# Row-id broadcast for the later one-hot lookups moved from TensorE and ScalarE to DMAs through a DRAM scratch tensor

A Trainium2 kernel in raw Bass, reviewed for correctness before it was run.

## The reference

~~~python
import numpy as np
import jax
import jax.numpy as jnp
def _softmax(x, axis=-1):
    return jax.nn.softmax(x, axis=axis)
def _gelu(x):
    return jax.nn.gelu(x, approximate=True)
def _silu(x):
    return jax.nn.silu(x)
def _sigmoid(x):
    return jax.nn.sigmoid(x)
def _layernorm(x, axis=-1, eps=1e-05):
    m = jnp.mean(x, axis=axis, keepdims=True)
    v = jnp.var(x, axis=axis, keepdims=True)
    return (x - m) / jnp.sqrt(v + eps)
def _scatter_add(tgt, idx, src, axis=0):
    return tgt.at[idx].add(src)
def _segment_sum(src, seg, n):
    return jax.ops.segment_sum(src, seg, n)
kernel_name = 'mk_dlrm_tower_d1_rec_r8_892607'
def setup_inputs(seed: int=0):
    np.random.seed(seed)
    _w = jnp.asarray
    def _rec_inputs():
        import jax
        import jax.numpy as jnp
        _tk = jax.random.key(seed)
        ids = jnp.stack([jax.random.randint(jax.random.fold_in(_tk, 200 + f), (512,), 0, v, jnp.int32) for f, v in enumerate([1000, 1250, 12500, 1250, 12500, 1000, 125000, 1000, 12500, 1250, 12500, 1000, 1250, 1250, 1250, 1250, 1250, 12500, 1000, 1250, 1000, 1250, 1000, 1000, 1000, 1000])], axis=1)
        tbl_0 = 0.05 * jax.random.normal(jax.random.fold_in(_tk, 500 + 0), (1000, 128), jnp.float32)
        tbl_1 = 0.05 * jax.random.normal(jax.random.fold_in(_tk, 500 + 1), (1250, 128), jnp.float32)
        tbl_2 = 0.05 * jax.random.normal(jax.random.fold_in(_tk, 500 + 2), (12500, 128), jnp.float32)
        tbl_3 = 0.05 * jax.random.normal(jax.random.fold_in(_tk, 500 + 3), (1250, 128), jnp.float32)
        tbl_4 = 0.05 * jax.random.normal(jax.random.fold_in(_tk, 500 + 4), (12500, 128), jnp.float32)
        tbl_5 = 0.05 * jax.random.normal(jax.random.fold_in(_tk, 500 + 5), (1000, 128), jnp.float32)
        tbl_6 = 0.05 * jax.random.normal(jax.random.fold_in(_tk, 500 + 6), (125000, 128), jnp.float32)
        tbl_7 = 0.05 * jax.random.normal(jax.random.fold_in(_tk, 500 + 7), (1000, 128), jnp.float32)
        tbl_8 = 0.05 * jax.random.normal(jax.random.fold_in(_tk, 500 + 8), (12500, 128), jnp.float32)
        tbl_9 = 0.05 * jax.random.normal(jax.random.fold_in(_tk, 500 + 9), (1250, 128), jnp.float32)
        tbl_10 = 0.05 * jax.random.normal(jax.random.fold_in(_tk, 500 + 10), (12500, 128), jnp.float32)
        tbl_11 = 0.05 * jax.random.normal(jax.random.fold_in(_tk, 500 + 11), (1000, 128), jnp.float32)
        tbl_12 = 0.05 * jax.random.normal(jax.random.fold_in(_tk, 500 + 12), (1250, 128), jnp.float32)
        tbl_13 = 0.05 * jax.random.normal(jax.random.fold_in(_tk, 500 + 13), (1250, 128), jnp.float32)
        tbl_14 = 0.05 * jax.random.normal(jax.random.fold_in(_tk, 500 + 14), (1250, 128), jnp.float32)
        tbl_15 = 0.05 * jax.random.normal(jax.random.fold_in(_tk, 500 + 15), (1250, 128), jnp.float32)
        tbl_16 = 0.05 * jax.random.normal(jax.random.fold_in(_tk, 500 + 16), (1250, 128), jnp.float32)
        tbl_17 = 0.05 * jax.random.normal(jax.random.fold_in(_tk, 500 + 17), (12500, 128), jnp.float32)
        tbl_18 = 0.05 * jax.random.normal(jax.random.fold_in(_tk, 500 + 18), (1000, 128), jnp.float32)
        tbl_19 = 0.05 * jax.random.normal(jax.random.fold_in(_tk, 500 + 19), (1250, 128), jnp.float32)
        tbl_20 = 0.05 * jax.random.normal(jax.random.fold_in(_tk, 500 + 20), (1000, 128), jnp.float32)
        tbl_21 = 0.05 * jax.random.normal(jax.random.fold_in(_tk, 500 + 21), (1250, 128), jnp.float32)
        tbl_22 = 0.05 * jax.random.normal(jax.random.fold_in(_tk, 500 + 22), (1000, 128), jnp.float32)
        tbl_23 = 0.05 * jax.random.normal(jax.random.fold_in(_tk, 500 + 23), (1000, 128), jnp.float32)
        tbl_24 = 0.05 * jax.random.normal(jax.random.fold_in(_tk, 500 + 24), (1000, 128), jnp.float32)
        tbl_25 = 0.05 * jax.random.normal(jax.random.fold_in(_tk, 500 + 25), (1000, 128), jnp.float32)
        _rk = jax.random.fold_in(_tk, 7)
        r_dense_features = -0.000520686 + 1.00062 * jax.random.normal(jax.random.fold_in(_rk, 101), (512, 128), jnp.float32)
        W_top1 = 0.0405887 * jax.random.normal(jax.random.fold_in(_tk, 801), (607, 512), jnp.float32)
        W_top2 = 0.0441942 * jax.random.normal(jax.random.fold_in(_tk, 802), (512, 256), jnp.float32)
        W_top3 = 0.0625 * jax.random.normal(jax.random.fold_in(_tk, 803), (256, 1), jnp.float32)
        b_top1 = jnp.zeros((512,), jnp.float32)
        b_top2 = jnp.zeros((256,), jnp.float32)
        return (r_dense_features, ids, tbl_0, tbl_1, tbl_2, tbl_3, tbl_4, tbl_5, tbl_6, tbl_7, tbl_8, tbl_9, tbl_10, tbl_11, tbl_12, tbl_13, tbl_14, tbl_15, tbl_16, tbl_17, tbl_18, tbl_19, tbl_20, tbl_21, tbl_22, tbl_23, tbl_24, tbl_25, W_top1, b_top1, W_top2, b_top2, W_top3)
    r_dense_features, ids, tbl_0, tbl_1, tbl_2, tbl_3, tbl_4, tbl_5, tbl_6, tbl_7, tbl_8, tbl_9, tbl_10, tbl_11, tbl_12, tbl_13, tbl_14, tbl_15, tbl_16, tbl_17, tbl_18, tbl_19, tbl_20, tbl_21, tbl_22, tbl_23, tbl_24, tbl_25, W_top1, b_top1, W_top2, b_top2, W_top3 = _rec_inputs()
    def _L0_rec_setup():
        import jax, jax.numpy as jnp
        import numpy as np
        NUM_SPARSE = 26
        EMBED_DIM = 128
        BATCH = 2048
        key = jax.random.key(seed)
        k1, k2 = jax.random.split(key)
        dense_features = jax.random.normal(k1, (BATCH, EMBED_DIM), dtype=jnp.float32)
        sparse_features = jax.random.normal(k2, (BATCH, NUM_SPARSE, EMBED_DIM), dtype=jnp.float32)
        return {'dense_features': dense_features, 'sparse_features': sparse_features}
    _L0_rec_all = _L0_rec_setup()
    _L0_rec_in = {k: v for k, v in _L0_rec_all.items() if k in ()}
    del _L0_rec_all
    return {'r_dense_features': r_dense_features, 'ids': ids, 'tbl_0': tbl_0, 'tbl_1': tbl_1, 'tbl_2': tbl_2, 'tbl_3': tbl_3, 'tbl_4': tbl_4, 'tbl_5': tbl_5, 'tbl_6': tbl_6, 'tbl_7': tbl_7, 'tbl_8': tbl_8, 'tbl_9': tbl_9, 'tbl_10': tbl_10, 'tbl_11': tbl_11, 'tbl_12': tbl_12, 'tbl_13': tbl_13, 'tbl_14': tbl_14, 'tbl_15': tbl_15, 'tbl_16': tbl_16, 'tbl_17': tbl_17, 'tbl_18': tbl_18, 'tbl_19': tbl_19, 'tbl_20': tbl_20, 'tbl_21': tbl_21, 'tbl_22': tbl_22, 'tbl_23': tbl_23, 'tbl_24': tbl_24, 'tbl_25': tbl_25, 'W_top1': W_top1, 'b_top1': b_top1, 'W_top2': W_top2, 'b_top2': b_top2, 'W_top3': W_top3}
def reference(r_dense_features, ids, tbl_0, tbl_1, tbl_2, tbl_3, tbl_4, tbl_5, tbl_6, tbl_7, tbl_8, tbl_9, tbl_10, tbl_11, tbl_12, tbl_13, tbl_14, tbl_15, tbl_16, tbl_17, tbl_18, tbl_19, tbl_20, tbl_21, tbl_22, tbl_23, tbl_24, tbl_25, W_top1, b_top1, W_top2, b_top2, W_top3):
    import jax
    import jax.numpy as jnp
    def _L0_rec_ref(dense_features, sparse_features):
        import jax, jax.numpy as jnp
        import numpy as np
        NUM_SPARSE = 26
        EMBED_DIM = 128
        BATCH = 2048
        F = NUM_SPARSE + 1
        combined = jnp.concatenate([dense_features[:, None, :], sparse_features], axis=1)
        interactions = jnp.einsum('bfd,bgd->bfg', combined, combined)
        iu, ju = jnp.triu_indices(F, k=1)
        interactions_flat = interactions[:, iu, ju]
        return jnp.concatenate([dense_features, interactions_flat], axis=1)
    e = jnp.stack([tbl_0[ids[:, 0]], tbl_1[ids[:, 1]], tbl_2[ids[:, 2]], tbl_3[ids[:, 3]], tbl_4[ids[:, 4]], tbl_5[ids[:, 5]], tbl_6[ids[:, 6]], tbl_7[ids[:, 7]], tbl_8[ids[:, 8]], tbl_9[ids[:, 9]], tbl_10[ids[:, 10]], tbl_11[ids[:, 11]], tbl_12[ids[:, 12]], tbl_13[ids[:, 13]], tbl_14[ids[:, 14]], tbl_15[ids[:, 15]], tbl_16[ids[:, 16]], tbl_17[ids[:, 17]], tbl_18[ids[:, 18]], tbl_19[ids[:, 19]], tbl_20[ids[:, 20]], tbl_21[ids[:, 21]], tbl_22[ids[:, 22]], tbl_23[ids[:, 23]], tbl_24[ids[:, 24]], tbl_25[ids[:, 25]]], axis=1)
    z = _L0_rec_ref(r_dense_features, e)
    z = z.reshape(z.shape[0], -1)
    h = jnp.concatenate([z, r_dense_features], axis=1)
    h = jnp.maximum(h @ W_top1 + b_top1, 0.0)
    h = jnp.maximum(h @ W_top2 + b_top2, 0.0)
    y = h @ W_top3
    return y
_drawn_inputs = setup_inputs
def setup_inputs(seed=0):
    import zlib
    import numpy as np
    out = dict(_drawn_inputs(seed))
    spreads = {'b_top1': (0.0, 0.1), 'b_top2': (0.0, 0.1)}
    factors = {}
    for name, (base, spread) in spreads.items():
        noise = np.random.default_rng([zlib.crc32(name.encode()), seed]).standard_normal(out[name].shape)
        drawn = base * np.exp(spread * noise) if base else spread * noise
        out[name] = jnp.asarray(drawn.astype(out[name].dtype))
    for name, factor in factors.items():
        out[name] = (out[name] * factor).astype(out[name].dtype)
    return out
~~~

## The kernel before

This version passed the check below.

~~~python
import concourse.bass as bass
from concourse import mybir
from contextlib import ExitStack
fp32 = mybir.dt.float32
fp32r = mybir.dt.float32r
int32 = mybir.dt.int32
ALU = mybir.AluOpType
ACT = mybir.ActivationFunctionType
P = 128
D = 128
TABLES = 26
F = TABLES + 1
TILES = 4
BATCH = TILES * P
ONE_HOT = [18, 20, 22, 23, 24, 25, 0]
ROWS = 1000
CH = 8
CD = CH - 1
RP = ROWS // CH
GATHER = [i for i in range(TABLES) if i not in ONE_HOT]
NG = len(GATHER)
GROUPS = [(2, 1, 4), (6, 1, 4), (10, 1, 4), (14, 1, 4), (18, 2, 3)]
GROUP_AT = [sum(n for _, _, n in GROUPS[:g]) for g in range(len(GROUPS))]
assert [f + s * i for f, s, n in GROUPS for i in range(n)] == [i + 1 for i in GATHER]
Q = 32
SPG = 4
GB = 7
GROUPS_PER_ROUND = 8
ROUNDS = P // (SPG * GROUPS_PER_ROUND)
ROW_BUFS = 3
BETWEEN = [(1, 0, 0, 0, 2, 1, 0), (0, 0, 1, 1, 1, 1, 1), (0, 0, 1, 1, 1, 1, 1), (0,) * 7]
N1, N2 = 512, 256
C1, C2 = N1 // P, N2 // P
PAIRS = F * (F - 1) // 2
PAIR_LOADS = sum((f % GB > 0) + (-(-f // GB) < SPG) for f in range(F - 1))
def pair_row(f, g):
    return D + f * F - f * (f + 1) // 2 + g - f - 1
def load_pairs(sp, f, w_pairs, w_top1, loaded):
    k, g0 = divmod(f, GB)
    loads = 0
    if g0:
        n = min(GB, F - 1 - GB * k) - g0
        r = pair_row(f, f + 1)
        sp.dma_start(w_pairs[Q * k + f:Q * k + f + 1, g0:g0 + n, :],
                     w_top1[r:r + n, :].rearrange("(o g) n -> o g n", o=1)).then_inc(loaded, 16)
        k += 1
        loads += 1
    if k < SPG:
        r = pair_row(f, 1 + GB * k)
        sp.dma_start(w_pairs[Q * k + f:P:Q, :, :],
                     w_top1[r:r + GB * (SPG - k), :].rearrange("(k g) n -> k g n", g=GB)).then_inc(loaded, 16)
        loads += 1
    return loads
def dlrm_tower(nc, A, out):
    ctx = ExitStack()
    with ctx:
        def sb(name, shape, dt=fp32):
            return ctx.enter_context(nc.sbuf_tensor(name, shape, dt))
        def sem(name):
            return ctx.enter_context(nc.semaphore(name))
        ids = sb("ids_i", [P, TILES * TABLES], int32)
        ids_f = sb("ids_f", [P, TILES * TABLES])
        ids_T = sb("ids_T", [TABLES, BATCH], fp32r)
        ident = sb("ident", [P, P])
        ident_r = sb("ident_r", [TABLES, TABLES], fp32r)
        row_of = sb("row_of", [P, CH])
        zero = sb("zero", [P, 1])
        one = sb("one", [P, 1])
        minus_row = sb("minus_row", [P, 1])
        far = sb("far", [RP, BATCH])
        dense = sb("dense", [P, TILES, D])
        dense_T = sb("dense_T", [D, TILES, P])
        rows = sb("rows", [P, NG, ROW_BUFS, D])
        feat = sb("feat", [D, TILES, P, Q])
        RAWS, SPLITS = 3, 2
        HALF = CH * D // 2
        table = sb("table", [RP, RAWS, CH * D])
        table_hi = sb("table_hi", [RP, SPLITS, CH * D], fp32r)
        table_lo = sb("table_lo", [RP, SPLITS, CH * D], fp32r)
        ids_all = sb("ids_all", [P, SPLITS, BATCH])
        one_hot = sb("one_hot", [RP, SPLITS, CH, BATCH], fp32r)
        pairs = sb("pairs", [P, GB, TILES, SPG, P // SPG])
        w_pairs = sb("w_pairs", [P, GB, N1])
        w_dense = sb("w_dense", [P, 2, N1])
        w2 = sb("w2", [P, C1, N2])
        rows8 = sb("rows8", [C1 + 2 * C2, P])
        cols8 = sb("cols8", [P, C1 + 2 * C2])
        h1 = sb("h1", [P, C1, P])
        h2 = sb("h2", [P, C2, P])
        y = sb("y", [P, TILES])
        ps_gram = ctx.enter_context(nc.psum_tensor("ps_gram", [P, 2, GROUPS_PER_ROUND, P], fp32))
        ps_x = [ctx.enter_context(nc.psum_tensor(f"ps_x{b}", [P, 512], fp32)) for b in range(2)]
        ps_l = [ctx.enter_context(nc.psum_tensor(f"ps_l{b}", [P, 512], fp32)) for b in range(2)]
        s_ids = sem("s_ids")
        s_small = sem("s_small")
        s_dense = sem("s_dense")
        s_w1 = sem("s_w1")
        s_wd = sem("s_wd")
        s_w2 = sem("s_w2")
        s_first = sem("s_first")
        s_raw = [sem(f"s_raw{b}") for b in range(RAWS)]
        s_rows = [[sem(f"s_rows{t}_{g}") for g in range(len(GROUPS))] for t in range(TILES)]
        s_out = sem("s_out")
        s_memz = sem("s_memz")
        s_ident = sem("s_ident")
        s_zero = sem("s_zero")
        s_pad = sem("s_pad")
        s_idsf = sem("s_idsf")
        s_set = sem("s_set")
        s_idsT = sem("s_idsT")
        s_cols = sem("s_cols")
        s_bc = sem("s_bc")
        s_hi = sem("s_hi")
        s_lo = sem("s_lo")
        s_oh = sem("s_oh")
        s_far = sem("s_far")
        s_oh_act = sem("s_oh_act")
        s_consts = sem("s_consts")
        s_x = sem("s_x")
        s_xfree = [sem(f"s_xfree{b}") for b in range(2)]
        s_early = sem("s_early")
        s_early_out = sem("s_early_out")
        s_wds = sem("s_wds")
        s_gram = sem("s_gram")
        s_pk_act = sem("s_pk_act")
        s_pk_dve = sem("s_pk_dve")
        s_l = [sem(f"s_l{b}") for b in range(2)]
        s_tail = sem("s_tail")
        s_tail_out = sem("s_tail_out")
        s_lfree = [sem(f"s_lfree{b}") for b in range(2)]
        IN_LAYER1 = ROUNDS + 1
        order = [("rows", t, g) for t in range(TILES) for g in range(len(GROUPS))]
        early = order[:len(ONE_HOT) - 1]
        between, at = {}, len(early)
        uses = [("dense",)] + [("look", i) for i in range(len(ONE_HOT))]
        for t in range(TILES):
            for step in range(ROUNDS + 3):
                n = BETWEEN[t][step]
                between[t, step] = order[at:at + n]
                at += n
                if t and step == IN_LAYER1:
                    uses += [("out", t - 1)]
                uses += between[t, step]
        uses += [("out", TILES - 1)]
        assert at == len(order)
        use_of = {u: n for n, u in enumerate(uses)}
        def bank_of(use):
            return use_of[use] % 2
        def wait_bank(eng, use):
            n = use_of[use]
            if n >= 2:
                eng.wait_ge(s_xfree[n % 2], n // 2)
        def wait_feat(eng, t):
            if t < 2:
                eng.wait_ge(s_early_out, len([u for u in early if u[1] <= t]))
            n = use_of.get(("rows", t, len(GROUPS) - 1), use_of[("look", len(ONE_HOT) - 1)])
            eng.wait_ge(s_xfree[n % 2], n // 2 + 1)
            eng.wait_ge(s_xfree[1 - n % 2], (n + 1) // 2)
        def rows_bank(u):
            if u in early:
                n = early.index(u)
                return ps_gram[:, n % 2, 0:4, :].rearrange("d f p -> d (f p)"), s_early, s_early_out, n
            return ps_x[bank_of(u)][:, :], s_x, s_xfree[bank_of(u)], use_of[u]
        BC = [len(range(b, len(ONE_HOT), 2)) for b in range(2)]
        def l_done(t, layer):
            return 2 * t + layer
        def l_before(b, t, layer):
            return BC[b] + l_done(t, layer) - 1
        def layer1_column(t, c):
            if t == TILES - 1 and c == C1 - 1:
                return ps_gram[:, 0, 0, :]
            return ps_l[c // 2][:, (c % 2) * P:(c % 2) * P + P]
        def feat_fields(t, f, step, n):
            return feat[:, t, :, f:f + step * (n - 1) + 1:step].rearrange("d p f -> d f p")
        block = ctx.enter_context(nc.Block())
        @block.sync
        def _(sp):
            def load_table(i):
                sp.dma_start(table[:, i % RAWS, :], A[f"tbl_{ONE_HOT[i]}"].rearrange("(p c) d -> p (c d)", c=CH))\
                  .then_inc(s_raw[i % RAWS], 16)
            sp.dma_start(ids[:, :], A["ids"].rearrange("(p t) f -> p (t f)", t=TILES)).then_inc(s_ids, 16)
            for half, landed in ((0, s_first), (1, s_raw[0])):
                sp.dma_start(table[:, 0, half * HALF:half * HALF + HALF],
                             A[f"tbl_{ONE_HOT[0]}"].rearrange("(p c) d -> p (c d)", c=CH)
                             [:, half * HALF:half * HALF + HALF]).then_inc(landed, 16)
            sp.dma_start(dense[:, :, :], A["r_dense_features"].rearrange("(p t) d -> p t d", t=TILES))\
              .then_inc(s_dense, 16)
            sp.dma_start(rows8[0:C1, :], A["b_top1"].rearrange("(c p) -> c p", p=P)).then_inc(s_small, 16)
            sp.dma_start(rows8[C1:C1 + C2, :], A["b_top2"].rearrange("(c p) -> c p", p=P)).then_inc(s_small, 16)
            sp.dma_start(rows8[C1 + C2:C1 + 2 * C2, :], A["W_top3"].rearrange("(c p) o -> c (p o)", p=P))\
              .then_inc(s_small, 16)
            for i in range(1, len(ONE_HOT)):
                if i >= RAWS:
                    sp.wait_ge(s_lo, i - RAWS + 2)
                load_table(i)
                if i == RAWS - 1:
                    for half, r0 in enumerate((0, D + PAIRS)):
                        sp.dma_start(w_dense[:, half, :], A["W_top1"][r0:r0 + D, :]).then_inc(s_wd, 16)
                    sp.wait_ge(s_zero, 2)
                if i >= RAWS - 1:
                    n = 3
                    first = n * (i - RAWS + 1)
                    for f in range(first, first + n if i + 1 < len(ONE_HOT) else F - 1):
                        load_pairs(sp, f, w_pairs, A["W_top1"], s_w1)
            sp.dma_start(w2[:, :, :], A["W_top2"].rearrange("(c p) n -> p c n", p=P)).then_inc(s_w2, 16)
            for b in range(2):
                sp.wait_ge(s_xfree[b], len(range(b, len(uses), 2)))
            sp.dma_start(out.rearrange("(p t) c -> p (t c)", t=TILES), y[:, :]).then_inc(s_out, 16)
            sp.wait_ge(s_out, 16)
        @block.gpsimd
        def _(pool):
            pool.memset(ident[:, :], 0.0).then_inc(s_memz, 1)
            pool.wait_ge(s_memz, 1)
            pool.affine_select(out=ident[:, :], in_=ident[:, :], compare_op=ALU.not_equal, fill=1.0,
                               base=0, pattern=[[-1, P]], channel_multiplier=1).then_inc(s_ident, 1)
            pool.iota(row_of[:, :], pattern=[[1, CH]], base=0, channel_multiplier=CH,
                      allow_small_or_imprecise_dtypes=True).then_inc(s_ident, 1)
            pool.wait_ge(s_ids, 16)
            for t in range(TILES):
                if t >= ROW_BUFS:
                    _, full, _, use = rows_bank(("rows", t - ROW_BUFS, len(GROUPS) - 1))
                    pool.wait_ge(full, use + 1)
                for g, (_, _, n) in enumerate(GROUPS):
                    for at in range(GROUP_AT[g], GROUP_AT[g] + n):
                        col = t * TABLES + GATHER[at]
                        pool.indirect_dma_start(
                            rows[:, at, t % ROW_BUFS, :], None, A[f"tbl_{GATHER[at]}"],
                            bass.IndirectOffsetOnAxis(ap=ids[:, col:col + 1], axis=0),
                        ).then_inc(s_rows[t][g], 16)
        def read_by(u):
            return (nc.scalar, nc.vector)[bank_of(u)]
        def out_layer_out(eng, copy, t):
            u = ("out", t)
            if read_by(u) is eng:
                eng.wait_ge(s_x, use_of[u] + 1)
                copy(y[:, t:t + 1], ps_x[bank_of(u)][:, 0:1]).then_inc(s_xfree[bank_of(u)], 1)
        def in_order(op, dst, src, *args, **kw):
            return op(dst.rearrange("n (m j) -> n j m", j=SPG), src.rearrange("n (j m) -> n j m", j=SPG), *args, **kw)
        def rows_out(eng, copy, groups):
            for u in groups:
                if read_by(u) is eng:
                    evac_rows(eng, copy, *u[1:])
        def evac_rows(eng, copy, t, g):
            f, step, n = GROUPS[g]
            bank, full, free, use = rows_bank(("rows", t, g))
            eng.wait_ge(full, use + 1)
            copy(feat_fields(t, f, step, n), bank[:, 0:n * P].rearrange("d (f p) -> d f p", p=P)).then_inc(free, 1)
        def pack(eng, copy, t, h, quadrants, done):
            eng.wait_ge(s_gram, ROUNDS * t + h + 1)
            for j in quadrants:
                for k in range(SPG):
                    n = min(GB, F - 1 - GB * k)
                    m = GROUPS_PER_ROUND
                    at = (F - 1) * j + GB * k
                    src = ps_gram[Q * j:Q * j + Q, h % 2, :, at:at + n]
                    last = copy(pairs[Q * k:Q * k + Q, 0:n, t, j, m * h:m * h + m],
                                src.rearrange("f m g -> f g m"))
            last.then_inc(done, 1)
        @block.scalar
        def _(act):
            def copy(dst, src):
                return act.activation(dst, src, ACT.Copy)
            def zero_pads(t):
                act.activation(feat[:, t:t + 2, :, F:Q].rearrange("d t p f -> d (t p) f"),
                               zero[:, :].unsqueeze(2).to_broadcast([D, 2 * P, Q - F]), ACT.Copy)\
                   .then_inc(s_pad, 1)
            def ids_out(i):
                act.wait_ge(s_bc, i + 1)
                if i >= SPLITS:
                    act.wait_ge(s_oh, CD * (i - SPLITS + 1))
                copy(ids_all[:, i % SPLITS, :], ps_l[i % 2][:, :]).then_inc(s_lfree[i % 2], 1)
            def split_hi(i):
                act.wait_ge(s_raw[i % RAWS], 16 * (i // RAWS + 1))
                if i >= SPLITS:
                    act.wait_ge(s_x, use_of[("look", i - SPLITS)] + 1)
                copy(table_hi[:, i % SPLITS, :], table[:, i % RAWS, :]).then_inc(s_hi, 1)
            def split_hi_first(half, landed):
                act.wait_ge(landed, 16)
                at = slice(half * HALF, half * HALF + HALF)
                copy(table_hi[:, 0, at], table[:, 0, at]).then_inc(s_hi, 1)
            def compare_ids(i):
                b = i % SPLITS
                if i == 0:
                    act.wait_ge(s_consts, 1)
                if i >= SPLITS:
                    act.wait_ge(s_x, use_of[("look", i - SPLITS)] + 1)
                act.wait_ge(s_lfree[i % 2], i // 2 + 1)
                if i:
                    act.wait_ge(s_oh_act, i)
                act.activation(far[:, :], ids_all[0:RP, b, :], ACT.Abs, bias=minus_row[0:RP, :])\
                   .then_inc(s_far, 1)
                act.wait_ge(s_far, i + 1)
                act.activation(one_hot[:, b, CH - 1, :], far[:, :], ACT.Relu, bias=one[0:RP, :], scale=-1.0)\
                   .then_inc(s_oh_act, 1)
            def looked_out(i):
                use = ("look", i)
                act.wait_ge(s_x, use_of[use] + 1)
                dst = feat[:, :, :, ONE_HOT[i] + 1]
                copy(dst, ps_x[bank_of(use)][:, :].rearrange("d (t p) -> d t p", t=TILES))\
                    .then_inc(s_xfree[bank_of(use)], 1)
            act.wait_ge(s_zero, 1)
            zero_pads(0)
            act.wait_ge(s_ident, 1)
            copy(ident_r[:, :], ident[0:TABLES, 0:TABLES]).then_inc(s_idsT, 1)
            split_hi_first(0, s_first)
            act.wait_ge(s_set, 1)
            copy(ids_T[:, :], ps_gram[0:TABLES, 0, 0:TILES, :]).then_inc(s_idsT, 1)
            split_hi_first(1, s_raw[0])
            ids_out(0)
            compare_ids(0)
            split_hi(1)
            ids_out(1)
            act.wait_ge(s_x, 1)
            src = ps_x[0][:, :].rearrange("d (t p) -> d t p", t=TILES)
            for t in range(TILES):
                copy(dense_T[:, t, :].rearrange("d (j m) -> d j m", j=SPG),
                     src[:, t, :].rearrange("d (m j) -> d j m", j=SPG))
            copy(feat[:, :, :, 0], src).then_inc(s_xfree[0], 1)
            act.wait_ge(s_set, 2)
            copy(cols8[:, :], ps_gram[:, 1, 0, 0:C1 + 2 * C2]).then_inc(s_cols, 1)
            compare_ids(1)
            for i in range(len(ONE_HOT)):
                if i + 2 < len(ONE_HOT):
                    ids_out(i + 2)
                    split_hi(i + 2)
                looked_out(i)
                if i + 2 < len(ONE_HOT):
                    compare_ids(i + 2)
                if i:
                    evac_rows(act, copy, *early[i - 1][1:])
                if i == len(ONE_HOT) - 2:
                    zero_pads(2)
            act.wait_ge(s_cols, 1)
            def layer2_out(t):
                act.wait_ge(s_l[1], l_done(t, 2))
                in_order(act.activation, h2[:, 1, :], ps_l[1][:, 0:P], ACT.Relu, bias=cols8[:, C1 + 1:C1 + 2])\
                    .then_inc(s_lfree[1], 1)
            for t in range(TILES):
                rows_out(act, copy, between[t, 0])
                for h in range(ROUNDS):
                    pack(act, copy, t, h, (2, 3), s_pk_act)
                    rows_out(act, copy, between[t, h + 1])
                if t:
                    layer2_out(t - 1)
                    out_layer_out(act, copy, t - 1)
                rows_out(act, copy, between[t, IN_LAYER1] + between[t, IN_LAYER1 + 1])
                act.wait_ge(s_l[1], l_done(t, 1))
                for c in (2, 3):
                    if c == 3 and t == TILES - 1:
                        last.then_inc(s_lfree[1], 1)
                        act.wait_ge(s_tail, 1)
                    last = act.activation(h1[:, c, :], layer1_column(t, c), ACT.Relu, bias=cols8[:, c:c + 1])
                last.then_inc(s_lfree[1] if t < TILES - 1 else s_tail_out, 1)
            layer2_out(TILES - 1)
            out_layer_out(act, copy, TILES - 1)
        @block.vector
        def _(dve):
            def copy(dst, src):
                return dve.tensor_copy(dst, src)
            dve.memset(zero[:, :], 0.0).then_inc(s_zero, 1)
            half = GB // 2 + 1
            dve.memset(w_pairs[:, 0:half, :], 0.0)
            dve.wait_ge(s_ids, 16)
            copy(ids_f[:, :], ids[:, :]).then_inc(s_idsf, 1)
            dve.memset(w_pairs[:, half:GB, :], 0.0).then_inc(s_zero, 1)
            def split_lo(i):
                b = i % SPLITS
                dve.wait_ge(s_hi, i + 2)
                if i >= SPLITS:
                    dve.wait_ge(s_x, use_of[("look", i - SPLITS)] + 1)
                dve.tensor_tensor(table_lo[:, b, :], table[:, i % RAWS, :], table_hi[:, b, :].bitcast(fp32),
                                  ALU.subtract).then_inc(s_lo, 1)
            def split_lo_first(half):
                dve.wait_ge(s_hi, half + 1)
                at = slice(half * HALF, half * HALF + HALF)
                dve.tensor_tensor(table_lo[:, 0, at], table[:, 0, at], table_hi[:, 0, at].bitcast(fp32),
                                  ALU.subtract).then_inc(s_lo, 1)
            def compare_ids(i):
                b = i % SPLITS
                dve.wait_ge(s_lfree[i % 2], i // 2 + 1)
                if i >= SPLITS:
                    dve.wait_ge(s_x, use_of[("look", i - SPLITS)] + 1)
                for c in range(CD):
                    dve.tensor_scalar(one_hot[:, b, c, :], ids_all[0:RP, b, :], row_of[0:RP, c:c + 1], None,
                                      ALU.is_equal).then_inc(s_oh, 1)
            dve.memset(one[:, :], 1.0)
            dve.wait_ge(s_ident, 2)
            dve.tensor_scalar(minus_row[:, :], row_of[:, CH - 1:CH], -1.0, None, ALU.mult).then_inc(s_consts, 1)
            for i in range(len(ONE_HOT)):
                if i:
                    split_lo(i)
                else:
                    split_lo_first(0)
                    split_lo_first(1)
                compare_ids(i)
            dve.wait_ge(s_wd, 32)
            dve.tensor_tensor(w_dense[:, 0, :], w_dense[:, 0, :], w_dense[:, 1, :], ALU.add).then_inc(s_wds, 1)
            dve.wait_ge(s_cols, 1)
            def relu(dst, src, bias):
                return dve.tensor_scalar(dst, src, bias, 0.0, ALU.add, ALU.max)
            def layer2_out(t):
                dve.wait_ge(s_l[0], l_done(t, 2))
                in_order(relu, h2[:, 0, :], ps_l[0][:, 0:P], cols8[:, C1:C1 + 1]).then_inc(s_lfree[0], 1)
            for t in range(TILES):
                rows_out(dve, copy, between[t, 0])
                for h in range(ROUNDS):
                    pack(dve, copy, t, h, (0, 1), s_pk_dve)
                    rows_out(dve, copy, between[t, h + 1])
                if t:
                    layer2_out(t - 1)
                    out_layer_out(dve, copy, t - 1)
                rows_out(dve, copy, between[t, IN_LAYER1] + between[t, IN_LAYER1 + 1])
                dve.wait_ge(s_l[0], l_done(t, 1))
                for c in (0, 1):
                    last = relu(h1[:, c, :], layer1_column(t, c), cols8[:, c:c + 1])
                last.then_inc(s_lfree[0], 1)
            layer2_out(TILES - 1)
            out_layer_out(dve, copy, TILES - 1)
        @block.tensor
        def _(pe):
            def keep_warm(n):
                for _ in range(n):
                    pe.transpose(ps_l[1][:, 0:P], ident[:, :], ident[:, :])
            pe.wait_ge(s_ident, 1)
            keep_warm(8)
            pe.wait_ge(s_idsf, 1)
            for t in range(TILES):
                last = pe.transpose(ps_gram[0:TABLES, 0, t, :], ids_f[:, t * TABLES:t * TABLES + TABLES], ident[:, :])
            last.then_inc(s_set, 1)
            def broadcast_ids(i):
                if i == 0:
                    pe.wait_ge(s_idsT, 2)
                if i >= 2:
                    pe.wait_ge(s_lfree[i % 2], i // 2)
                tb = ONE_HOT[i]
                pe.matmul(ps_l[i % 2][:, :], ident_r[:, tb:tb + 1].to_broadcast([TABLES, P]), ids_T[:, :],
                          start=True, stop=True).then_inc(s_bc, 1)
            def lookup(i):
                b = i % SPLITS
                use = ("look", i)
                wait_bank(pe, use)
                pe.wait_ge(s_hi, i + 2)
                pe.wait_ge(s_lo, i + 2)
                for c in range(CH):
                    if c < CD:
                        pe.wait_ge(s_oh, CD * i + c + 1)
                    else:
                        pe.wait_ge(s_oh_act, i + 1)
                    pe.matmul(ps_x[bank_of(use)][:, :], table_hi[:, b, c * D:c * D + D], one_hot[:, b, c, :],
                              start=(c == 0), stop=False)
                    last = pe.matmul(ps_x[bank_of(use)][:, :], table_lo[:, b, c * D:c * D + D], one_hot[:, b, c, :],
                                     start=False, stop=(c == CH - 1))
                last.then_inc(s_x, 1)
            def transpose_rows(t, g):
                u = ("rows", t, g)
                bank, full, free, use = rows_bank(u)
                if u not in early:
                    wait_bank(pe, u)
                elif use >= 2:
                    pe.wait_ge(free, use - 1)
                elif use == 1:
                    pe.wait_ge(s_cols, 1)
                pe.wait_ge(s_rows[t][g], 16 * GROUPS[g][2])
                for n in range(GROUPS[g][2]):
                    last = pe.transpose(bank[:, n * P:n * P + P],
                                        rows[:, GROUP_AT[g] + n, t % ROW_BUFS, :], ident[:, :])
                last.then_inc(full, 1)
            def grams(t, h):
                r = ROUNDS * t + h
                if h == 0:
                    wait_feat(pe, t)
                    if t % 2 == 0:
                        pe.wait_ge(s_pad, t // 2 + 1)
                if r < 2:
                    pe.wait_ge(s_early_out, len(early) - (r == len(early) % 2))
                else:
                    pe.wait_ge(s_pk_act, r - 1)
                    pe.wait_ge(s_pk_dve, r - 1)
                for m in range(GROUPS_PER_ROUND):
                    at = (h * GROUPS_PER_ROUND + m) * SPG
                    samples = feat[:, t, at:at + SPG, :]
                    last = pe.matmul(ps_gram[:, h % 2, m, 0:SPG * (F - 1)], samples.rearrange("d s f -> d (s f)"),
                                     samples[:, :, 1:F], start=True, stop=True)
                last.then_inc(s_gram, 1)
            def layer1(t):
                if t == 0:
                    pe.wait_ge(s_wds, 1)
                    pe.wait_ge(s_w1, 16 * PAIR_LOADS)
                def column(c):
                    return layer1_column(t, c)
                def from_dense(c):
                    pe.matmul(column(c), w_dense[:, 0, c * P:c * P + P], dense_T[:, t, :], start=True, stop=False)
                def from_pairs(c):
                    for g in range(GB):
                        kp = P if GB * (SPG - 1) + g < F - 1 else P - Q
                        last = pe.matmul(column(c), w_pairs[0:kp, g, c * P:c * P + P],
                                         pairs[0:kp, g, t, :, :].rearrange("p j m -> p (j m)"),
                                         start=False, stop=(g == GB - 1))
                    return last
                pe.wait_ge(s_lfree[0], l_before(0, t, 1))
                from_dense(0)
                pe.wait_ge(s_pk_act, ROUNDS * (t + 1))
                pe.wait_ge(s_pk_dve, ROUNDS * (t + 1))
                from_pairs(0)
                from_dense(1)
                from_pairs(1).then_inc(s_l[0], 1)
                if t:
                    out_layer(t - 1)
                for u in between[t, IN_LAYER1]:
                    transpose_rows(*u[1:])
                pe.wait_ge(s_lfree[1], l_before(1, t, 1))
                for c in (2, 3):
                    if c == 3:
                        if t == TILES - 1:
                            last.then_inc(s_l[1], 1)
                        for u in between[t, IN_LAYER1 + 1]:
                            transpose_rows(*u[1:])
                    from_dense(c)
                    last = from_pairs(c)
                last.then_inc(s_l[1] if t < TILES - 1 else s_tail, 1)
            def layer2(t):
                if t == 0:
                    pe.wait_ge(s_w2, 16)
                for m in range(C2):
                    for c in range(C1):
                        if m == 0 and c % 2 == 0:
                            b = c // 2
                            pe.wait_ge(s_lfree[b], l_before(b, t, 2))
                        if m == 0 and c == C1 - 1 and t == TILES - 1:
                            pe.wait_ge(s_tail_out, 1)
                        last = pe.matmul(ps_l[m][:, 0:P], w2[:, c, m * P:m * P + P], h1[:, c, :],
                                         start=(c == 0), stop=(c == C1 - 1))
                    last.then_inc(s_l[m], 1)
            def out_layer(t):
                u = ("out", t)
                wait_bank(pe, u)
                pe.wait_ge(s_lfree[0], l_before(0, t, 2) + 1)
                pe.wait_ge(s_lfree[1], l_before(1, t, 2) + 1)
                for m in range(C2):
                    last = pe.matmul(ps_x[bank_of(u)][:, 0:1], h2[:, m, :], cols8[:, C1 + C2 + m:C1 + C2 + m + 1],
                                     start=(m == 0), stop=(m == C2 - 1))
                last.then_inc(s_x, 1)
            keep_warm(5)
            broadcast_ids(0)
            pe.wait_ge(s_dense, 16)
            for t in range(TILES):
                last = pe.transpose(ps_x[0][:, t * P:t * P + P], dense[:, t, :], ident[:, :])
            last.then_inc(s_x, 1)
            broadcast_ids(1)
            pe.wait_ge(s_small, 48)
            pe.transpose(ps_gram[:, 1, 0, 0:C1 + 2 * C2], rows8[:, :], ident[0:C1 + 2 * C2, 0:C1 + 2 * C2])\
              .then_inc(s_set, 1)
            for i in range(len(ONE_HOT)):
                if i + 2 < len(ONE_HOT):
                    broadcast_ids(i + 2)
                lookup(i)
                if i:
                    transpose_rows(*early[i - 1][1:])
            for t in range(TILES):
                for u in between[t, 0]:
                    transpose_rows(*u[1:])
                for h in range(ROUNDS):
                    grams(t, h)
                    for u in between[t, h + 1]:
                        transpose_rows(*u[1:])
                if t:
                    layer2(t - 1)
                layer1(t)
            layer2(TILES - 1)
            out_layer(TILES - 1)
_IN = (["r_dense_features", "ids"] + [f"tbl_{i}" for i in range(TABLES)]
       + ["W_top1", "b_top1", "W_top2", "b_top2", "W_top3"])
def kernel(**inputs):
    import numpy as _np
    import concourse.bacc as _bacc
    from concourse import mybir as _mybir
    from concourse.bass_utils import run_bass_kernel_spmd as _run
    nc = _bacc.Bacc("TRN2", target_bir_lowering=False, num_devices=1)
    arrays, args = {}, {}
    for name in _IN:
        a = _np.ascontiguousarray(inputs[name])
        arrays[f"in_{name}_dram"] = a
        args[name] = nc.dram_tensor(f"in_{name}_dram", a.shape, _mybir.dt.from_np(a.dtype),
                                    kind="ExternalInput").ap()
    out = nc.dram_tensor("out_0_dram", (BATCH, 1), _mybir.dt.float32, kind="ExternalOutput").ap()
    dlrm_tower(nc, args, out)
    r = _run(nc, [arrays], core_ids=[0])
    return r.results[0]["out_0_dram"]
~~~

## The change

The one-hot lookups need each table's row ids replicated on every partition. Lookups 0 and 1 keep the TensorE broadcast into `ps_l` and the ScalarE copy. For lookups 2 to 6 the transposed ids are stored once to a DRAM tensor, `ids_dram`, and each row is read back by a stride-0 DMA straight into the free half of `ids_all`. This takes five matmuls off TensorE and five 512-column copies off ScalarE, and the SP queue paces the reloads with the comparison semaphores.

~~~diff
--- before.py
+++ after.py
@@ -77,8 +77,9 @@
         table = sb("table", [RP, RAWS, CH * D])
         table_hi = sb("table_hi", [RP, SPLITS, CH * D], fp32r)
         table_lo = sb("table_lo", [RP, SPLITS, CH * D], fp32r)
         ids_all = sb("ids_all", [P, SPLITS, BATCH])
+        ids_dram = nc.dram_tensor("ids_dram", (TABLES, BATCH), fp32).ap()
         one_hot = sb("one_hot", [RP, SPLITS, CH, BATCH], fp32r)
         pairs = sb("pairs", [P, GB, TILES, SPG, P // SPG])
         w_pairs = sb("w_pairs", [P, GB, N1])
         w_dense = sb("w_dense", [P, 2, N1])
@@ -108,8 +109,10 @@
         s_idsf = sem("s_idsf")
         s_set = sem("s_set")
         s_idsT = sem("s_idsT")
         s_cols = sem("s_cols")
+        s_ids_dram = sem("s_ids_dram")
+        s_spread = [sem(f"s_spread{b}") for b in range(SPLITS)]
         s_bc = sem("s_bc")
         s_hi = sem("s_hi")
         s_lo = sem("s_lo")
         s_oh = sem("s_oh")
@@ -160,13 +163,18 @@
             if u in early:
                 n = early.index(u)
                 return ps_gram[:, n % 2, 0:4, :].rearrange("d f p -> d (f p)"), s_early, s_early_out, n
             return ps_x[bank_of(u)][:, :], s_x, s_xfree[bank_of(u)], use_of[u]
-        BC = [len(range(b, len(ONE_HOT), 2)) for b in range(2)]
+        BC = [1, 1]
         def l_done(t, layer):
             return 2 * t + layer
         def l_before(b, t, layer):
             return BC[b] + l_done(t, layer) - 1
+        def wait_ids_all(eng, i):
+            if i < SPLITS:
+                eng.wait_ge(s_lfree[i], 1)
+            else:
+                eng.wait_ge(s_spread[i % SPLITS], 16 * (i // SPLITS))
         def layer1_column(t, c):
             if t == TILES - 1 and c == C1 - 1:
                 return ps_gram[:, 0, 0, :]
             return ps_l[c // 2][:, (c % 2) * P:(c % 2) * P + P]
@@ -188,12 +196,20 @@
             sp.dma_start(rows8[0:C1, :], A["b_top1"].rearrange("(c p) -> c p", p=P)).then_inc(s_small, 16)
             sp.dma_start(rows8[C1:C1 + C2, :], A["b_top2"].rearrange("(c p) -> c p", p=P)).then_inc(s_small, 16)
             sp.dma_start(rows8[C1 + C2:C1 + 2 * C2, :], A["W_top3"].rearrange("(c p) o -> c (p o)", p=P))\
               .then_inc(s_small, 16)
-            for i in range(1, len(ONE_HOT)):
+            for i in range(1, RAWS):
+                load_table(i)
+            sp.wait_ge(s_idsT, 2)
+            sp.dma_start(ids_dram, ids_T[:, :].bitcast(fp32)).then_inc(s_ids_dram, 16)
+            sp.wait_ge(s_ids_dram, 16)
+            for i in range(2, len(ONE_HOT)):
+                sp.wait_ge(s_oh, CD * (i - SPLITS + 1))
+                sp.wait_ge(s_oh_act, i - SPLITS + 1)
+                sp.dma_start(ids_all[:, i % SPLITS, :], ids_dram[ONE_HOT[i]:ONE_HOT[i] + 1, :].to_broadcast([P, BATCH]))                  .then_inc(s_spread[i % SPLITS], 16)
                 if i >= RAWS:
                     sp.wait_ge(s_lo, i - RAWS + 2)
-                load_table(i)
+                    load_table(i)
                 if i == RAWS - 1:
                     for half, r0 in enumerate((0, D + PAIRS)):
                         sp.dma_start(w_dense[:, half, :], A["W_top1"][r0:r0 + D, :]).then_inc(s_wd, 16)
                     sp.wait_ge(s_zero, 2)
@@ -265,11 +281,9 @@
                                zero[:, :].unsqueeze(2).to_broadcast([D, 2 * P, Q - F]), ACT.Copy)\
                    .then_inc(s_pad, 1)
             def ids_out(i):
                 act.wait_ge(s_bc, i + 1)
-                if i >= SPLITS:
-                    act.wait_ge(s_oh, CD * (i - SPLITS + 1))
-                copy(ids_all[:, i % SPLITS, :], ps_l[i % 2][:, :]).then_inc(s_lfree[i % 2], 1)
+                copy(ids_all[:, i, :], ps_l[i][:, :]).then_inc(s_lfree[i], 1)
             def split_hi(i):
                 act.wait_ge(s_raw[i % RAWS], 16 * (i // RAWS + 1))
                 if i >= SPLITS:
                     act.wait_ge(s_x, use_of[("look", i - SPLITS)] + 1)
@@ -283,9 +297,9 @@
                 if i == 0:
                     act.wait_ge(s_consts, 1)
                 if i >= SPLITS:
                     act.wait_ge(s_x, use_of[("look", i - SPLITS)] + 1)
-                act.wait_ge(s_lfree[i % 2], i // 2 + 1)
+                wait_ids_all(act, i)
                 if i:
                     act.wait_ge(s_oh_act, i)
                 act.activation(far[:, :], ids_all[0:RP, b, :], ACT.Abs, bias=minus_row[0:RP, :])\
                    .then_inc(s_far, 1)
@@ -320,9 +334,8 @@
             copy(cols8[:, :], ps_gram[:, 1, 0, 0:C1 + 2 * C2]).then_inc(s_cols, 1)
             compare_ids(1)
             for i in range(len(ONE_HOT)):
                 if i + 2 < len(ONE_HOT):
-                    ids_out(i + 2)
                     split_hi(i + 2)
                 looked_out(i)
                 if i + 2 < len(ONE_HOT):
                     compare_ids(i + 2)
@@ -376,9 +389,9 @@
                 dve.tensor_tensor(table_lo[:, 0, at], table[:, 0, at], table_hi[:, 0, at].bitcast(fp32),
                                   ALU.subtract).then_inc(s_lo, 1)
             def compare_ids(i):
                 b = i % SPLITS
-                dve.wait_ge(s_lfree[i % 2], i // 2 + 1)
+                wait_ids_all(dve, i)
                 if i >= SPLITS:
                     dve.wait_ge(s_x, use_of[("look", i - SPLITS)] + 1)
                 for c in range(CD):
                     dve.tensor_scalar(one_hot[:, b, c, :], ids_all[0:RP, b, :], row_of[0:RP, c:c + 1], None,
@@ -429,12 +442,10 @@
             last.then_inc(s_set, 1)
             def broadcast_ids(i):
                 if i == 0:
                     pe.wait_ge(s_idsT, 2)
-                if i >= 2:
-                    pe.wait_ge(s_lfree[i % 2], i // 2)
                 tb = ONE_HOT[i]
-                pe.matmul(ps_l[i % 2][:, :], ident_r[:, tb:tb + 1].to_broadcast([TABLES, P]), ids_T[:, :],
+                pe.matmul(ps_l[i][:, :], ident_r[:, tb:tb + 1].to_broadcast([TABLES, P]), ids_T[:, :],
                           start=True, stop=True).then_inc(s_bc, 1)
             def lookup(i):
                 b = i % SPLITS
                 use = ("look", i)
@@ -550,10 +561,8 @@
             pe.wait_ge(s_small, 48)
             pe.transpose(ps_gram[:, 1, 0, 0:C1 + 2 * C2], rows8[:, :], ident[0:C1 + 2 * C2, 0:C1 + 2 * C2])\
               .then_inc(s_set, 1)
             for i in range(len(ONE_HOT)):
-                if i + 2 < len(ONE_HOT):
-                    broadcast_ids(i + 2)
                 lookup(i)
                 if i:
                     transpose_rows(*early[i - 1][1:])
             for t in range(TILES):
~~~

## The check

The check is the build for the chip, then a run in the instruction-level simulator with its race detector on. The run must end, and the outputs must be finite and agree with the reference within bounds. The ways it can end:

A. it passes
B. a data race: two accesses to the same memory (SBUF, PSUM or DRAM) that nothing orders, a PSUM bank conflict among them
C. a semaphore race: a wait that different increments can meet, or an increment or clear that is not ordered with a wait and can change what the wait sees
D. deadlock or hang: instructions wait on each other for ever, whether the build finds the cycle, the simulator stops, or the run times out
E. NaN or inf turns up in an output or on the way
F. wrong values: finite, but they differ from the reference by more than the check allows
G. a read of memory that was never written or still holds another tile's data, or an access out of bounds
H. the build refuses the kernel: no space, an operand or instruction that the hardware rules do not allow, or a check of the builder such as low-precision accumulation
I. the chip stops the program with an error

## The review, before the run

**`ids_all`, the doubtful place.** It has two halves. Half b is written by `ids_out(b)` once, then by the spread DMAs for i = b+2, b+4 and so on. Its readers are the seven `is_equal` instructions on VectorE and the `ACT.Abs` on ScalarE.

Before spread i, SP waits `s_oh >= CD * (i - SPLITS + 1)` and `s_oh_act >= i - SPLITS + 1`. For i = 2 these are 7 and 1, for i = 3 they are 14 and 2, and for i = 6 they are 35 and 5. Each equals the total after `compare_ids(i - 2)`.

The `Abs` that reads `ids_all` increments only `s_far`. However, the `Relu` waits `s_far >= i + 1` before it raises `s_oh_act`, so that read is covered too. The earlier ScalarE write reaches SP through `s_lfree`, then VectorE, then `s_oh`. Both write-after-read and write-after-write are ordered.

**`s_spread`.** Half 0 receives i = 2, 4, 6, and `16 * (i // SPLITS)` gives 16, 32, 48. Half 1 receives i = 3, 5, with waits of 16 and 32. Spread i+2 is issued only after both engines have finished `compare_ids(i)`, and each of them waited for spread i. Two DMAs on one of these semaphores are therefore never in flight together, and no partial count can satisfy a wait early.

**`ids_dram`.** It is written once, after `sp.wait_ge(s_idsT, 2)`; the second increment is the `ids_T` copy itself. It is read only after `s_ids_dram >= 16`, so the DRAM read-after-write is ordered by completion. All 26 × 512 elements are written. `ids_T` is never overwritten, so TensorE may read it at the same time.

**Shapes and dtypes.** The fp32r source is bitcast to fp32, so the store needs no cast on the SP queue. A `[1, 512]` row broadcast to `[128, 512]` has step 0 on the source side only, which is allowed. The destination takes its partitions from dim 0. The added `dram_tensor` call gives no `kind`; this is a builder detail not shown used elsewhere in the code.

**`s_lfree` and `BC`.** Each `ps_l` bank now gets one id increment, so `BC = [1, 1]` is right. `l_before(b, 0, 1)` is 1 (ids drained). `l_before(b, 0, 2)` is 2 (layer 1 drained). `out_layer(0)` waits for 3. Later tiles add two per tile. The last tile's `s_tail_out` path still gives one layer-1 increment.

**Deadlock.**
- SP reaches `s_idsT >= 2` with `ids`, table 0, dense, the biases and tables 1 and 2 already issued. Nothing ScalarE needs before that copy lies further down the SP queue.
- At i = 3, SP needs `compare_ids(1)`, which uses `ids_out(1)` and, through the splits ahead of it, needs table 1. Both are available.
- ScalarE blocks in `split_hi(3)` on `load_table(3)`, which needs `s_oh` 14, `s_oh_act` 2 and `s_lo` 2. All come from earlier work.
- `split_hi(4)` in loop trip 2 needs `load_table(4)`, which needs `s_oh_act` 3. That was raised by `compare_ids(2)` in trip 0.
- Trips 3 and 4 follow the same pattern with `s_oh_act` 4 and 5. No cycle was found.

**Lost transitive ordering.** The removed ScalarE wait on `s_oh` and TensorE wait on `s_lfree` guarded only `ids_all` and `ps_l`. `table_hi` and `one_hot` reuse still waits `s_x` of lookup i−2. TensorE still waits `s_idsT >= 2` before rows reuse `ps_gram`.

**Checked and safe.**
- Tables 1 and 2 load in the new short loop and tables 3 to 6 inside the second loop, so none is skipped or loaded twice.
- `table` reuse keeps `s_lo >= i - RAWS + 2`.
- `load_pairs` still covers f = 0 to 25 over i = 2 to 6, behind `s_zero >= 2`.
- `w_dense` still loads at i = 2.
- `broadcast_ids(1)` follows the warm-up transposes into `ps_l[1]` on the same engine.
- Three added semaphores bring the count to about 64, and SBUF use is unchanged.

**Numerics.** Row `ONE_HOT[i]` of `ids_T` is what the matmul replicated. The ids used are below 1000 and already passed through the same fp32r tile exactly.

Least trust: the SP waits that pace the spread DMAs, closed by the counts above, then the builder's view of the scratch tensor.

A 0.91, B 0.02, C 0.015, D 0.015, E 0.005, F 0.01, G 0.005, H 0.015, I 0.005

Forecast: A

## The result

The version passed the check.

## Which parts matter

Each of these was run through the same check:

- the change without its part at lines 269 to 287 (from `if i >= SPLITS:`) of the kernel before: deadlocked ("DeadlockException: Deadlock detected! / simulate(): machine quiescent with 9 timeline(s) still parked — deadlock: /   core 0 I-1060: parked on DeviceAcquire { device: Engine { engine: PE, component: WAIT_STAGE }, role: OTHER, parts: DeviceParts { mask: 65535, mode: 0 } }")

## Why

The version passes, with the race detector on. One run with a part left out shows that the reader-side wait is needed. The rest below rests on counts in the code.

**Which semaphore tells ScalarE that the ids are there.** After the change `ids_out` is called only for 0 and 1, so each `s_lfree` gets one increment from the id copies. Later fills of `ids_all` are DMAs that raise `s_spread`. `wait_ids_all` follows that split: `eng.wait_ge(s_lfree[i], 1)` for the first two lookups, then `eng.wait_ge(s_spread[i % SPLITS], 16 * (i // SPLITS))`.

The run without lines 269 to 287 keeps the old `ids_out` body and the old ScalarE wait. The old `ids_out` body changes nothing for i = 0 and 1, the only calls left. The old wait `act.wait_ge(s_lfree[i % 2], i // 2 + 1)` does matter: `compare_ids(2)`, called in trip 0 of ScalarE's lookup loop, asks for `s_lfree[0] >= 2`, and only 1 has come.

The next increment of `s_lfree[0]` in code order is VectorE's layer-1 Relu of tile 0, after its lookup loop. That waits for `s_l[0]`, which TensorE raises in `layer1(0)`, after its own lookup loop. TensorE gets no further than the last chunk of `lookup(2)`, which waits `s_oh_act >= 3`. ScalarE would raise that at the end of the same `compare_ids(2)`. So the increment ScalarE waits for needs VectorE and TensorE to get past their lookup loops, and both need ScalarE first: VectorE itself stops at `split_lo(3)`, which waits `s_hi >= 5` from ScalarE's `split_hi(3)` in trip 1.

The tool reports a deadlock with nine parked timelines and names one on PE. This fits, but the message does not print the waits; the cycle is read from the code.

**Overwriting a half of `ids_all`.** Both engines read each half. In the old code ScalarE was the writer as well, and its own read in `compare_ids` came earlier in its program, with the Relu waiting on `s_far`; it needed only VectorE's `s_oh`. SP has no such order, so the change adds `sp.wait_ge(s_oh_act, i - SPLITS + 1)` beside the `s_oh` wait. For i = 2 the pair is 7 and 1; for i = 6 it is 35 and 5. The Abs that reads the ids is covered because the Relu waits `s_far` before raising `s_oh_act`. Without the second wait the DMA could overwrite ids that the Abs still reads (not run).

**The DRAM scratch.** The store follows `sp.wait_ge(s_idsT, 2)`, and the reads follow `sp.wait_ge(s_ids_dram, 16)`. Being on one queue would not be enough: the Trainium skill's page "DMA: Bandwidth & Descriptors" says that a DMA reading an earlier DMA's output must wait for its completion semaphore. Dropping that wait was not run.

**The `ps_l` counts.** `BC = [1, 1]` matches the single id increment per bank. `layer1(0)` then waits for 1. With the old `[4, 3]` it would wait for 4 on `s_lfree[0]` before any layer-1 output could raise it, which would hang (not run).

**Table loads behind the new waits.** `load_table(3)` to `load_table(6)` now follow the SP waits on the comparisons. `load_table(4)` needs `s_oh_act >= 3`, raised by `compare_ids(2)` in trip 0, while `split_hi(4)` first needs that table in trip 2. No load waits for a comparison that needs it.

The runs do not settle which of the other edits is needed on its own, nor whether the change is faster.

## On a chip

The pass shows neither the speed of the DMA broadcast against the removed matmuls and copies, nor that the ids go through the fp32r tile unchanged on silicon; nothing shown settles either. The ordering through DRAM and a repeated source row agree with the DMA page of the Trainium skill, but no chip run of this kernel is shown.

## The review in hindsight

The forecast was right. Two steps decided it. One counted SP's paired waits on `s_oh` and `s_oh_act` for each spread DMA, and saw that the Abs is covered through `s_far`. The other walked ScalarE's `split_hi` calls against the table loads that now sit behind those waits, and found no cycle.

The counts hold: 16, 32, 48 on one half, 16 and 32 on the other, one id increment per `ps_l` bank, and 64 semaphores in all.

One point is thin. The review quotes the threshold `16 * (i // SPLITS)` and says of the two readers that each "waited for spread i", but it does not name `wait_ids_all` or the `s_lfree` wait it replaces. The run with that part left out hangs, so the switch of semaphore on the reading side deserved its own line. The review put the least trust in SP's pacing waits and the scratch tensor, and neither gave trouble.

## What to carry to other kernels

When fills of a buffer move from an engine to a DMA, move every reader's wait for those fills to the new semaphore and recount the old one. In the run with that part left out, a single reader left on the old semaphore waited for an increment that, by the code, came only from a later phase, and the kernel hung. Look also for orders that the old writer had from its own program and the new writer must get from a wait. A DMA that reads back what another DMA stored is not ordered after it by being on the same queue; a wait for that DMA's completion semaphore, as here, orders it.
